# A change to a kernel

A Trainium2 kernel in Tile for eight cores. Each change is traced through the code before it is run; then its result is given, and at the end why.

## The inputs

From the reference program:

~~~python
kernel_name = 'mk_xattn_seq_d2_seqx_r8_f164f6'
~~~

The reference program's inputs, by name, type and shape, before any split over the cores:

~~~text
x: bfloat16 [8, 256, 160]
ctx_768: bfloat16 [8, 512, 96]
L0_xattn_n1_g: bfloat16 [160]
L0_xattn_n1_b: bfloat16 [160]
L0_xattn_q1: bfloat16 [160, 160]
L0_xattn_k1: bfloat16 [160, 160]
L0_xattn_v1: bfloat16 [160, 160]
L0_xattn_o1_w: bfloat16 [160, 160]
L0_xattn_o1_b: bfloat16 [160]
L0_xattn_n2_g: bfloat16 [160]
L0_xattn_n2_b: bfloat16 [160]
L0_xattn_q2: bfloat16 [160, 160]
L0_xattn_k2: bfloat16 [96, 160]
L0_xattn_v2: bfloat16 [96, 160]
L0_xattn_o2_w: bfloat16 [160, 160]
L0_xattn_o2_b: bfloat16 [160]
L0_xattn_n3_g: bfloat16 [160]
L0_xattn_n3_b: bfloat16 [160]
L0_xattn_ff_w1: bfloat16 [160, 1280]
L0_xattn_ff_b1: bfloat16 [1280]
L0_xattn_ff_w2: bfloat16 [640, 160]
L0_xattn_ff_b2: bfloat16 [160]
L1_xattn_Wq: bfloat16 [160, 160]
L1_xattn_Wk: bfloat16 [96, 160]
L1_xattn_Wv: bfloat16 [96, 160]
L1_xattn_Wq_ca: bfloat16 [4, 160]
L1_xattn_Wk_ca: bfloat16 [96, 160]
L1_xattn_Wv_ca: bfloat16 [96, 160]
L1_xattn_Wout: bfloat16 [160, 160]
L1_xattn_b_out: bfloat16 [160]
~~~

## The kernel

This version passes the check below. Parts that the changes do not touch are left out, as marked.

~~~python
from concourse import mybir
import concourse.bass as bass
BF = mybir.dt.bfloat16
F32 = mybir.dt.float32
I32 = mybir.dt.int32
ACTF = mybir.ActivationFunctionType
ALU = mybir.AluOpType
AX = mybir.AxisListType
ET = mybir.EngineType
def input_shard_spec():
    b = ("core_a", "core_b", "hbm")
    return {"x": (b, None, None), "ctx_768": (b, None, None)}
def kernel(tc, ins, outs):
    nc = tc.nc
    out = outs[0]
    L0 = lambda n: ins["L0_xattn_" + n]
    L1 = lambda n: ins["L1_xattn_" + n]
    S8 = 8.0 ** -0.5
    S20 = 20.0 ** -0.5
    G = nc.gpsimd
    V = nc.vector
    A = nc.scalar
    with (
        tc.tile_pool(name="sb", bufs=1) as sb,
        tc.tile_pool(name="pp", bufs=4) as pp,
        tc.psum_pool(name="ps", bufs=1) as psp,
    ):
        def T(name, shape, dt=BF):
            return sb.tile(shape, dt, name=name)
        cnt = [0, 0]
        def PB(bank, shape, dt=F32):
            cnt[0] += 1
            return psp.tile(shape, dt, name="b%d_%d" % (bank, cnt[0]), offset=2048 * bank)
        def MS(shape, dt=F32):
            return PB(7, shape, dt)
        def AV(shape=(128, 512), dt=F32):
            return PB(6, list(shape), dt)
        def SC():
            cnt[1] ^= 1
            return PB(3 - 3 * cnt[1], [128, 3, 512])
        def mm(o, l, r, start=True, stop=True, **kw):
            nc.tensor.matmul(o, l, r, start=start, stop=stop, **kw)
        with tc.manual_schedule(engines={ET.PE, ET.DVE, ET.Activation, ET.Pool}):
            def wload(name, src, bias=None):
                t = T(name, [81 if bias is not None else 80, 2, src.shape[1]])
                SP.dma_start(out=t[0:80], in_=src.rearrange("(k p) n -> p k n", p=80))
                if bias is not None:
                    SP.dma_start(out=t[80:81, 1, :], in_=bias.rearrange("(o n) -> o n", o=1))
                return t
            def gbload(n):
                t = T(n + "gb_b", [80, 2, 2])
                with nc.allow_non_contiguous_dma(reason="tiny"):
                    SP.dma_start(out=t[:, 0, :], in_=L0(n + "_g").rearrange("(k p) -> p k", p=80))
                    SP.dma_start(out=t[:, 1, :], in_=L0(n + "_b").rearrange("(k p) -> p k", p=80))
                return t, T(n + "gb", [80, 2, 2], F32)
            def load(name, src):
                t = T(name, list(src.shape))
                SP.dma_start(out=t[:], in_=src[:, :])
                return t
            SP = nc.sync
# ... lines 61 to 106 left out
            V.tensor_scalar(mask[:], lid[:], plf[:, 0:1], None, ALU.is_equal)
            def ln_stats(xin, n):
                st = T("st" + n, [128, 6], F32)
                mv = T("mv" + n, [128, 2], F32)
                rs = T("rs" + n, [128, 1], F32)
                V.bn_stats(st[:], xin)
                V.bn_aggr(mv[:], st[:])
                V.tensor_scalar(rs[:], mv[:, 1:2], 1e-5, None, ALU.add)
                G.tensor_tensor(rs[:], rs[:], nhalf[:], ALU.pow)
                return mv, rs
            def ln_norm(xin, n, mv, rs):
                xn = T("xn" + n, [128, 160])
                V.tensor_scalar(xn[:], xin, mv[:, 0:1], rs[:, 0:1], ALU.subtract, ALU.mult)
                return xn
            def transp80(src, pt, ident_n=128):
                for k in range(2):
                    nc.tensor.transpose(pt[:, k, :], src[:, 80 * k:80 * k + 80], ident[:ident_n, :ident_n])
            def ln_hT(xn, gb, hT, cols, banks):
                if len(banks) == 1:
                    pt = PB(banks[0], [80, 2, 128], BF)
                    ps = [pt[:, 0, :], pt[:, 1, :]]
                else:
                    ps = [PB(bk, [80, 128], BF)[:] for bk in banks]
                for k in range(2):
                    nc.tensor.transpose(ps[k], xn[:, 80 * k:80 * k + 80], ident[:])
                for k in range(2):
                    if k < len(banks) - 1:
                        A.activation(hT[0:80, k, cols], ps[k], ACTF.Identity, bias=gb[:, 1, k:k + 1], scale=gb[:, 0, k:k + 1])
                    else:
                        V.tensor_scalar(hT[0:80, k, cols], ps[k], gb[:, 0, k:k + 1], gb[:, 1, k:k + 1], ALU.mult, ALU.add)
            reps = {}
            def rep(w, name):
                r = T(name, [80, 2, 4, 32])
                G.tensor_copy(r[:], w[0:80, :, None, 128:160].to_broadcast([80, 2, 4, 32]))
                reps[id(w)] = r
            def wblk(w, k, blk):
                if blk == 0:
                    return w[0:80, k, 0:128]
                return reps[id(w)][:, k].rearrange("p a b -> p (a b)")
            def projT(ps, w, blk, hT, cols):
                for k in range(2):
                    mm(ps, wblk(w, k, blk), hT[0:80, k, cols], start=(k == 0), stop=(k == 1))
            def qmask(ps, dst):
                V.tensor_tensor(dst, ps[:, None, :].to_broadcast([128, 4, 128]),
                                mask[:, :, None].to_broadcast([128, 4, 128]), ALU.mult)
# ... lines 152 to 186 left out
            cnt[1] = 1
            def front():
                ps = MS([128, 256])
                projT(ps[:], k1, 1, h1T, slice(0, 256))
                V.tensor_copy(kT1[:, 1, :], ps[:])
                ps = AV([128, 320])
                for jt in range(2):
                    for k in range(2):
                        mm(ps[:, 160 * jt:160 * jt + 160], h1T[:, k, 128 * jt:128 * jt + 128], v1[0:80, k, :], start=(k == 0), stop=(k == 1))
                V.tensor_copy(va1[:, :, :, 0:8], ps[:].rearrange("p (t h d) -> p t h d", t=2, d=8))
            def rest1():
                for blk in range(2):
                    ps = MS([128, 128])
                    projT(ps[:], q1, blk, h1T, h1)
                    qmask(ps[:], qm1[1][:, blk])
                    yield 1
                ps = MS([128, 512])
                mm(ps[:], k2r[:].rearrange("p a b -> p (a b)"), ctxT[:])
                V.tensor_copy(kT2[:, 1, :], ps[:])
                yield 1
                for c in range(2):
                    ps = MS([128, 320])
                    for t in range(2):
                        mm(ps[:, 160 * t:160 * t + 160], ctxT[:, 128 * (2 * c + t):128 * (2 * c + t) + 128], v2[:])
                    V.tensor_copy(va2[:, 2 * c:2 * c + 2, :, 0:8], ps[:].rearrange("p (t h d) -> p t h d", t=2, d=8))
                    if c == 0:
                        yield 1
            class Att:
                def __init__(self, units, smat, avmat, scale, fin):
                    self.units, self.smat, self.avmat, self.scale, self.fin = units, smat, avmat, scale, fin
                    self.av, self.first = None, True
            tasks = []
            def spawn(gen, at=None):
                try:
                    t = [gen, next(gen), at is not None]
                    tasks.insert(len(tasks) if at is None else at, t)
                except StopIteration:
                    pass
            def step(t):
                try:
                    t[1] = next(t[0])
                except StopIteration:
                    tasks.remove(t)
            def pull():
                free, ran = True, False
                for i, t in enumerate(list(tasks)):
                    if t[1] > 0:
                        t[1] -= 1
                        if i == 0 and t[1] < 2:
                            free = False
                    elif free and not ran:
                        step(t)
                        ran = True
            def lazy(gen):
                yield 0
                yield from gen
            def finish(t):
                while t in tasks:
                    step(t)
            def finish_all():
                while tasks:
                    step(tasks[0])
            def groups_of(a):
                gs = [a.units[i:i + 3] for i in range(0, len(a.units), 3)]
                return [Group(a, us, i == len(gs) - 1) for i, us in enumerate(gs)]
            class Group:
                def __init__(self, a, us, last):
                    self.a, self.us, self.last = a, us, last
                def scores(self):
                    self.sc = SC()
                    for s, u in enumerate(self.us):
                        self.a.smat(u, self.sc[:, s, :])
                def consume(self):
                    self.p = pp.tile([128, 3, 512], BF, name="p")
                    m = len(self.us)
                    A.activation(self.p[:, 0:m, :], self.sc[:, 0:m, :], ACTF.Exp, scale=self.a.scale)
                def post(self):
                    a = self.a
                    if a.av is None:
                        a.av = AV([128, 512], F32)
                    for s, u in enumerate(self.us):
                        a.avmat(u, self.p[:, s, :], a)
                    if self.last:
                        spawn(a.fin(a.av), sum(t[2] for t in tasks))
            def stream(items, pre=None, hooks={}):
                n = len(items)
                for it in items[0:2]:
                    it.scores()
                if pre:
                    pre()
                for g, it in enumerate(items):
                    it.consume()
                    last = getattr(it, "last", False)
                    if last:
                        it.post()
                    if g + 2 < n:
                        items[g + 2].scores()
                    if not last and not (g + 1 < n and getattr(items[g + 1], "last", False)):
                        pull()
                    if not last:
                        it.post()
                    if g < n - 1:
                        pull()
                    if g in hooks:
                        hooks[g]()
            def attn8(qm, kT, va, njt, fin):
                units = []
                for kk in range(njt):
                    units += [(rg, kk, rg, 0) for rg in range(4)]
                units += [(4, jt, jt % 4, 1) for jt in range(njt)]
                def smat(u, o):
                    g, jt, rg, blk = u
                    r = slice(32 * rg, 32 * rg + 32)
                    mm(o, kT[r, blk, 128 * jt:128 * jt + 128], qm[r, blk, :, :].rearrange("p a b -> p (a b)"))
                def avmat(u, p, a):
                    g, jt, rg, blk = u
                    for lh in range(4):
                        h = 4 * g + lh
                        mm(a.av[:, 9 * h:9 * h + 9], p[:, 128 * lh:128 * lh + 128], va[:, jt, h, :],
                           start=a.first, stop=True, skip_group_check=True)
                        a.first = False
                return Att(units, smat, avmat, S8, fin)
            def norm(av, H, d, n, P=128):
                a3 = av[:P, 0:H * (d + 1)].rearrange("p (h e) -> p h e", e=d + 1)
                rl = T("rl" + n, [P, H], F32)
                V.reciprocal(rl[:], a3[:, :, d])
                o = T("on" + n, [P, H, d])
                V.tensor_tensor(o[:], a3[:, :, 0:d], rl[:, :, None].to_broadcast([P, H, d]), ALU.mult)
                return o[:].rearrange("p h e -> p (h e)")
            oTs = {}
            for n in ("10", "11", "20", "21", "30", "31"):
                oTs[n] = T("oT" + n, [81, 2, 128])
                G.memset(oTs[n][64:81, 1, :], 1.0)
            def otrans(o, n):
                pt = MS([80, 2, 128], BF)
                transp80(o, pt)
                V.tensor_copy(oTs[n][0:80], pt[:])
                return oTs[n]
            def oproj(oT, w, res, xo):
                ps = MS([128, 160])
                mm(ps[:], oT[0:80, 0, :], w[0:80, 0, :], True, False)
                mm(ps[:], oT[0:81, 1, :], w[0:81, 1, :], False, True)
                V.tensor_tensor(xo, ps[:], res, ALU.add)
            def chain(av, n, w, res, xo, gb, gbb, hT, banks):
                o = norm(av, 20, 8, n)
                yield 1
                oT = otrans(o, n)
                yield 0
                oproj(oT, w, res, xo)
                mv, rs = ln_stats(xo, n + "n")
                if gbb is not None:
                    V.tensor_copy(gb[:], gbb[:])
                yield 3
                xn = ln_norm(xo, n + "n", mv, rs)
                ln_hT(xn, gb, hT, slice(0, 128), banks)
                yield 0
            x1 = [T("x1%d" % h, [128, 160], F32) for h in range(2)]
            x2 = [T("x2%d" % h, [128, 160], F32) for h in range(2)]
            x3 = [T("x3%d" % h, [128, 160], F32) for h in range(2)]
            h2T = [T("h2T%d" % h, [80, 2, 128]) for h in range(2)]
            qm2 = [T("qm2%d" % h, [128, 2, 4, 128]) for h in range(2)]
            h3T = [T("h3T%d" % h, [81, 2, 128]) for h in range(2)]
            for h in range(2):
                G.memset(h3T[h][64:81, 1, :], 1.0)
            rep(q2, "q2r")
            chain1_ready = []
            def chain1(hf):
                def f(av):
                    yield from chain(av, "1%d" % hf, o1, x[:, hf, :], x1[hf][:], gb2, gb2b if hf == 0 else None, h2T[hf], ((7, 2), (7,))[hf])
                    for blk in range(2):
                        ps = MS([128, 128])
                        projT(ps[:], q2, blk, h2T[hf], slice(0, 128))
                        qmask(ps[:], qm2[hf][:, blk])
                        if blk == 0:
                            chain1_ready.append(hf)
                            yield 1
                return f
            def chain2(hf):
                def f(av):
                    yield from chain(av, "2%d" % hf, o2, x1[hf][:], x2[hf][:], gb3, gb3b if hf == 0 else None, h3T[hf], ((7,), (7, 5))[hf])
                return f
            spawn_rest = lambda: (front(), spawn(lazy(rest1())))
            stream([g for hf in range(2) for g in groups_of(attn8(qm1[hf], kT1, va1, 2, chain1(hf)))], pre=spawn_rest)
            while len(tasks) > 2:
                step(tasks[-1])
            while not chain1_ready:
                step(tasks[0])
            G.memset(b2z[:], 0.0)
            SP.dma_start(out=b2z[80:81, :], in_=L0("ff_b2").rearrange("(o n) -> o n", o=1))
            def gap20(w, name, rows):
                g = T(name, [rows, 8, 32])
                G.memset(g[:], 0.0)
                G.tensor_copy(g[:, :, 0:20], w[:].rearrange("p (h d) -> p h d", d=20))
                return g[:].rearrange("p h e -> p (h e)")
            kT3 = T("kT3", [128, 2, 512])
            wkg = gap20(wk, "wkg", 96)
            sel = T("sel", [80, 4, 32])
            G.memset(sel[:], 0.0)
            G.affine_select(out=sel[:], in_=sel[:], compare_op=ALU.not_equal, fill=1.0, base=0,
                            pattern=[[-20, 4], [-1, 32]], channel_multiplier=1)
            G.memset(sel[:, :, 20:32], 0.0)
            E = T("E", [96, 2, 128])
# ... lines 389 to 399 left out
            wqg = T("wqg", [128, 2, 8, 32])
            G.memset(wqg[:], 0.0)
            xg = T("xg", [128, 2, 8, 32])
            G.memset(xg[:], 0.0)
# ... lines 404 to 409 left out
            Mt = T("Mt", [80, 2, 32])
            Nt = T("Nt", [32, 160])
            wqcag = gap20(wqca, "wqcag", 4)
            caT = ctxT[:].rearrange("p (t j) -> p t j", j=128)[:, :, 127]
            def prepare():
                for blk in range(2):
                    ps = MS([128, 512])
                    mm(ps[:], wkg[:, 128 * blk:128 * blk + 128], ctxT[:])
                    V.tensor_copy(kT3[:, blk, :], ps[:])
                    yield 1
                for c in range(2):
                    ps = MS([128, 320])
                    for t in range(2):
                        mm(ps[:, 160 * t:160 * t + 160], ctxT[:, 128 * (2 * c + t):128 * (2 * c + t) + 128], wv[:])
                    V.tensor_copy(va3[:, 2 * c:2 * c + 2, :, 0:20], ps[:].rearrange("p (t h d) -> p t h d", t=2, d=20))
                    yield 1
                ps = MS([128, 320])
                for blk in range(2):
                    mm(ps[:, 160 * blk:160 * blk + 160], sel[:].rearrange("p a b -> p (a b)"), wq[:, blk, :])
                V.tensor_copy(wqg[:, :, :, 0:20], ps[:].rearrange("p (b h d) -> p b h d", b=2, d=20))
                yield 1
                ps = MS([96, 256])
                mm(ps[:], ca[:], wqcag)
                V.tensor_scalar(qcn[:].rearrange("p h e -> p (h e)"), ps[:], S20, None, ALU.mult)
                yield 1
                pt = MS([80, 2, 160], BF)
                for a in range(2):
                    for b in range(2):
                        nc.tensor.transpose(pt[:, a, 80 * b:80 * b + 80], wq[:, b, 80 * a:80 * a + 80], ident[:80, :80])
                V.tensor_copy(wqT[:], pt[:])
                yield 1
                pt = MS([128, 2, 96], BF)
                for blk in range(2):
                    nc.tensor.transpose(pt[:, blk, :], qcn[:, 4 * blk:4 * blk + 4, :].rearrange("p h e -> p (h e)"), ident[:96, :96])
                V.tensor_copy(qcT[:], pt[:])
                yield 1
                ps = MS([80, 2, 2, 4])
                for i, w in enumerate((wkca, wvca)):
                    for k in range(2):
                        mm(ps[:, i, k, :], w[:, 80 * k:80 * k + 80], caT)
                for i, dst in enumerate((kb, vb)):
                    V.tensor_tensor(dst[:], ps[:, i, :, None, :].to_broadcast([80, 2, 8, 4]),
                                    hmask[:, :, :, None].to_broadcast([80, 2, 8, 4]), ALU.mult)
                yield 1
                ps = MS([80, 512])
                for b in range(2):
                    for a in range(2):
                        mm(ps[:, 32 * b:32 * b + 32], wqT[:, a, 80 * b:80 * b + 80], kb[:, a, :, :].rearrange("p h t -> p (h t)"), start=(a == 0), stop=(a == 1))
                for a in range(2):
                    mm(ps[0:32, 64:224], vb[:, a, :, :].rearrange("p h t -> p (h t)"), wo[0:80, a, :], start=(a == 0), stop=(a == 1))
                V.tensor_scalar(Mt[:].rearrange("p a n -> p (a n)"), ps[:, 0:64], S20, None, ALU.mult)
                V.tensor_copy(Nt[:], ps[0:32, 64:224])
            FFB = ((0, 5), (1, 6), (2, 7), (3, 8), (4, 9), (5, 4), (8, 0), (9, 1), (10, 2), (11, 3))
            def ff1(hf, sc, lo, hi):
                for o, f in FFB[lo:hi]:
                    d = sc[:, o // 4, 128 * (o % 4):128 * (o % 4) + 128]
                    mm(d, w1[0:80, 0, 128 * f:128 * f + 128], h3T[hf][0:80, 0, :], True, False)
                    mm(d, w1[0:81, 1, 128 * f:128 * f + 128], h3T[hf][0:81, 1, :], False, True)
            ge = [T("ge%d" % h, [128, 640]) for h in range(2)]
            ff = [T("ff%d" % h, [128, 640]) for h in range(2)]
            def ffgelu(hf, sc):
                A.activation(ge[hf][:], sc[:].rearrange("p a b -> p (a b)")[:, 0:640], ACTF.Gelu)
            def ffmult(hf, sc):
                V.tensor_tensor(ff[hf][:, 0:512], sc[:, 2, :], ge[hf][:, 0:512], ALU.mult)
                V.tensor_tensor(ff[hf][:, 512:640], sc[:, 1, 128:256], ge[hf][:, 512:640], ALU.mult)
            xgT = T("xgT", [128, 2, 256])
            qT3 = T("qT3", [128, 2, 256])
            mnx = [T("mnx%d" % h, [96, 2, 4], F32) for h in range(2)]
            def ff2(hf):
                ps = AV([128, 160], F32)
                mm(ps[:], h3T[hf][0:81, 1, :], b2z[:], True, False)
                for f in range(5):
                    mm(ps[:], ff[hf][:, 128 * f:128 * f + 128], w2[:, f, :], start=False, stop=(f == 4))
                V.tensor_tensor(xg[:, hf, :, 0:20], ps[:].rearrange("p (h d) -> p h d", d=20),
                                x2[hf][:].rearrange("p (h d) -> p h d", d=20), ALU.add)
                return ps
            def xfinal(hf, ps):
                V.tensor_tensor(x3[hf][:], ps[:], x2[hf][:], ALU.add)
            def xtrans(hf):
                cols = slice(128 * hf, 128 * hf + 128)
                pt = MS([128, 2, 128], BF)
                for blk in range(2):
                    nc.tensor.transpose(pt[:, blk, :], xg[:, hf, 4 * blk:4 * blk + 4, :].rearrange("p h e -> p (h e)"), ident[:])
                V.tensor_copy(xgT[:, :, cols], pt[:])
            def qproj3(hf):
                cols = slice(128 * hf, 128 * hf + 128)
                ps = MS([128, 2, 128])
                for cb in range(2):
                    for rb in range(2):
                        mm(ps[:, cb, :], wqg[:, rb, 4 * cb:4 * cb + 4, :].rearrange("p h e -> p (h e)"), xgT[:, rb, cols],
                           start=(rb == 0), stop=(rb == 1))
                V.tensor_copy(qT3[:, :, cols], ps[:])
            class CaMax:
                def __init__(self, hf, before=None, after=None):
                    self.hf, self.before, self.after = hf, before, after
                def scores(self):
                    if self.before:
                        self.before()
                    cols = slice(128 * self.hf, 128 * self.hf + 128)
                    self.sc = SC()
                    self.ps = MS([96, 256])
                    for blk in range(2):
                        for lh in range(4):
                            r = slice(32 * lh, 32 * lh + 32)
                            d = self.sc[0:96, lh, 128 * blk:128 * blk + 128] if lh < 3 else self.ps[:, 128 * blk:128 * blk + 128]
                            mm(d, qcT[r, blk, :], xgT[r, blk, cols])
                    m = mnx[self.hf]
                    V.tensor_reduce(m[:, :, 0:3].rearrange("p b l -> p l b"), self.sc[0:96, :, 0:256].rearrange("p l (b j) -> p l b j", b=2),
                                    AX.X, ALU.max, negate=True)
                    V.tensor_reduce(m[:, :, 3], self.ps[:].rearrange("p (b j) -> p b j", b=2), AX.X, ALU.max, negate=True)
                    if self.after:
                        self.after()
                def consume(self):
                    pass
                def post(self):
                    pass
            scA = []
            def early_ff():
                scA.append(SC())
                ff1(0, scA[0], 0, 2)
            spawn(lazy(prepare()))
            stream([g for hf in range(2) for g in groups_of(attn8(qm2[hf], kT2, va2, 4, chain2(hf)))], hooks={12: early_ff})
            while len(tasks) > 1:
                step(tasks[-1] if not tasks[-1][2] else tasks[0])
            cB = tasks[0]
            scA = scA[0]
            ff1(0, scA, 2, 6)
            ffgelu(0, scA)
            step(cB)
            ff1(0, scA, 6, 10)
            step(cB)
            ffmult(0, scA)
            step(cB)
            ps = ff2(0)
            finish(cB)
            xfinal(0, ps)
            scB = SC()
            ff1(1, scB, 0, 6)
            ffgelu(1, scB)
            xtrans(0)
            ff1(1, scB, 6, 10)
            qproj3(0)
            ffmult(1, scB)
            CaMax(0).scores()
            ps = ff2(1)
            p2T = T("p2T", [32, 256])
            qcm = T("qcm", [128, 2, 96])
            def ca_query():
                V.tensor_tensor(qcn[:, :, 20:21], mnx[0][:].rearrange("p b l -> p (b l)")[:, :, None],
                                mnx[1][:].rearrange("p b l -> p (b l)")[:, :, None], ALU.min)
                pt = MS([128, 2, 96], BF)
                for blk in range(2):
                    nc.tensor.transpose(pt[:, blk, :], qcn[:, 4 * blk:4 * blk + 4, :].rearrange("p h e -> p (h e)"), ident[:96, :96])
                V.tensor_copy(qcm[:], pt[:])
            ca_av = []
            class CaGroup:
                def __init__(self, hs, first):
                    self.hs, self.first = hs, first
                def scores(self):
                    self.sc = SC()
                    for blk in range(2):
                        for jt in range(2):
                            for s, lh in enumerate(self.hs):
                                r = slice(32 * lh, 32 * lh + 32)
                                c = 96 * (2 * blk + jt)
                                mm(self.sc[:, s, c:c + 96], xgT[r, blk, 128 * jt:128 * jt + 128], qcm[r, blk, :])
                def consume(self):
                    m = len(self.hs)
                    self.p = pp.tile([128, 3, 512], BF, name="p")
                    A.activation(self.p[:, 0:m, 0:384], self.sc[:, 0:m, 0:384], ACTF.Exp)
                def post(self):
                    first = self.first
                    if first:
                        ca_av.append(MS([96, 512]))
                    av = ca_av[0]
                    for s, lh in enumerate(self.hs):
                        for blk in range(2):
                            h = 4 * blk + lh
                            for jt in range(2):
                                c = 96 * (2 * blk + jt)
                                mm(av[0:96, 21 * h:21 * h + 21], self.p[:, s, c:c + 96], xg[:, jt, h, 0:21],
                                   start=first, stop=True, skip_group_check=True)
                                first = False
                    if not self.first:
                        spawn(ca_tail(), 0)
            def ca_tail():
                c1 = norm(ca_av[0], 8, 20, "ca", 96)
                yield 0
                pt = MS([80, 2, 96], BF)
                transp80(c1, pt, 96)
                c1T = T("c1T", [80, 2, 96])
                V.tensor_copy(c1T[:], pt[:])
                yield 0
                p2s = MS([96, 8, 4])
                for k in range(2):
                    mm(p2s[:].rearrange("p h t -> p (h t)"), c1T[:, k, :], Mt[:, k, :], start=(k == 0), stop=(k == 1))
                mx = T("mx", [96, 8], F32)
                V.tensor_reduce(mx[:], p2s[:], AX.X, ALU.max)
                sd = T("sd", [96, 8, 4], F32)
                V.tensor_tensor(sd[:], p2s[:], mx[:, :, None].to_broadcast([96, 8, 4]), ALU.subtract)
                pe = T("pe", [96, 8, 4], F32)
                A.activation(pe[:], sd[:], ACTF.Exp)
                sm = T("sm", [96, 8], F32)
                V.tensor_reduce(sm[:], pe[:], AX.X, ALU.add)
                rsm = T("rsm", [96, 8], F32)
                V.reciprocal(rsm[:], sm[:])
                p2 = T("p2", [96, 8, 4])
                V.tensor_tensor(p2[:], pe[:], rsm[:, :, None].to_broadcast([96, 8, 4]), ALU.mult)
                yield 1
                pq = MS([32, 256])
                mm(pq[:], p2[:].rearrange("p h t -> p (h t)"), E[:].rearrange("p h j -> p (h j)"))
                V.tensor_copy(p2T[:], pq[:])
            mine = T("mine", [128, 2, 160])
            def attn20(hf, fin):
                cols = slice(128 * hf, 128 * hf + 128)
                def smat(h, o):
                    r = slice(32 * (h % 4), 32 * (h % 4) + 32)
                    for jt in range(4):
                        mm(o[:, 128 * jt:128 * jt + 128], kT3[r, h // 4, 128 * jt:128 * jt + 128], qT3[r, h // 4, cols])
                def avmat(h, p, a):
                    for jt in range(4):
                        mm(a.av[:, 21 * h:21 * h + 21], p[0:127, 128 * jt:128 * jt + 128], va3[0:127, jt, h, :],
                           start=a.first, stop=True, skip_group_check=True)
                        a.first = False
                return Att(list(range(8)), smat, avmat, S20, fin)
            def fin3(hf):
                def f(av):
                    o = norm(av, 8, 20, "3%d" % hf)
                    yield 0
                    oT = otrans(o, "3%d" % hf)
                    yield 0
                    if hf == 0:
                        oproj(oT, wo, x3[0][:], x3[0][:])
                    else:
                        po = MS([128, 160])
                        mm(po[:], oT[0:80, 0, :], wo[0:80, 0, :], True, False)
                        mm(po[:], oT[0:81, 1, :], wo[0:81, 1, :], False, False)
                        mm(po[:], p2T[:, 128:256], Nt[:], False, True)
                        V.tensor_tensor(mine[:, 1, :], po[:], x3[1][:], ALU.add)
                return f
            gA, gB = [groups_of(attn20(hf, fin3(hf))) for hf in range(2)]
            smax = CaMax(1, lambda: (xtrans(1), xfinal(1, ps)), lambda: qproj3(1))
            c0, c1 = CaGroup((0, 1, 2), True), CaGroup((3,), False)
            c0s = c0.scores
            c0.scores = lambda: (ca_query(), c0s())
            stream([gA[0], smax, gA[1], gA[2], c0, c1] + gB)
            while len(tasks) > 1:
                step(tasks[-1])
            pa = AV([128, 160], F32)
            mm(pa[:], p2T[:, 0:128], Nt[:])
            V.tensor_tensor(mine[:, 0, :], pa[:], x3[0][:], ALU.add)
            finish_all()
        every = T("every", [128, 8, 320])
        with tc.collective(replica_groups=[list(range(8))], shared_outs=[every[:]], sems=1) as cc:
            (recv,) = cc.sems
            inc = cc.remote_dma_broadcast_einops(every[:], mine[:].rearrange("p h d -> p (h d)"), remote_sem=recv,
                                                 repeat="R p f -> S p R f")
            cc.wait_inc(recv, inc, acquire=[every[:]])
        nc.sync.dma_start(out=out[:, :, :].rearrange("r (p h) d -> p r (h d)", h=2), in_=every[:])
~~~

## The check

Each version is built for the chip and then run in the instruction-level simulator with its race detector on. The run must end, and the outputs must be finite and agree with the reference within bounds. A version can fail by a data race, a semaphore race, a deadlock, NaN or inf, wrong values, a read of memory that it has not written, or a refusal by the build. The simulator fills memory that was never written with NaN and refuses most reads of bytes that still belong to an earlier tile. Tile gives a tile its slot at its first write; tiles of one tag take their slots in the order in which the code first writes them, while other ready work may be reordered; a deadlock over slots is found when the kernel is built.

## Change 1, to the kernel above

~~~diff
--- before.py
+++ after.py
@@ -285,7 +285,7 @@
                         pull()
                     if not last:
                         it.post()
-                    if g < n - 1:
+                    if g < n - 1 and not (getattr(items[g + 1], "last", False)):
                         pull()
                     if g in hooks:
                         hooks[g]()
@@ -313,64 +313,7 @@
                 o = T("on" + n, [P, H, d])
                 V.tensor_tensor(o[:], a3[:, :, 0:d], rl[:, :, None].to_broadcast([P, H, d]), ALU.mult)
                 return o[:].rearrange("p h e -> p (h e)")
-            oTs = {}
-            for n in ("10", "11", "20", "21", "30", "31"):
-                oTs[n] = T("oT" + n, [81, 2, 128])
-                G.memset(oTs[n][64:81, 1, :], 1.0)
-            def otrans(o, n):
-                pt = MS([80, 2, 128], BF)
-                transp80(o, pt)
-                V.tensor_copy(oTs[n][0:80], pt[:])
-                return oTs[n]
-            def oproj(oT, w, res, xo):
-                ps = MS([128, 160])
-                mm(ps[:], oT[0:80, 0, :], w[0:80, 0, :], True, False)
-                mm(ps[:], oT[0:81, 1, :], w[0:81, 1, :], False, True)
-                V.tensor_tensor(xo, ps[:], res, ALU.add)
-            def chain(av, n, w, res, xo, gb, gbb, hT, banks):
-                o = norm(av, 20, 8, n)
-                yield 1
-                oT = otrans(o, n)
-                yield 0
-                oproj(oT, w, res, xo)
-                mv, rs = ln_stats(xo, n + "n")
-                if gbb is not None:
-                    V.tensor_copy(gb[:], gbb[:])
-                yield 3
-                xn = ln_norm(xo, n + "n", mv, rs)
-                ln_hT(xn, gb, hT, slice(0, 128), banks)
-                yield 0
-            x1 = [T("x1%d" % h, [128, 160], F32) for h in range(2)]
-            x2 = [T("x2%d" % h, [128, 160], F32) for h in range(2)]
-            x3 = [T("x3%d" % h, [128, 160], F32) for h in range(2)]
-            h2T = [T("h2T%d" % h, [80, 2, 128]) for h in range(2)]
-            qm2 = [T("qm2%d" % h, [128, 2, 4, 128]) for h in range(2)]
-            h3T = [T("h3T%d" % h, [81, 2, 128]) for h in range(2)]
-            for h in range(2):
-                G.memset(h3T[h][64:81, 1, :], 1.0)
             rep(q2, "q2r")
-            chain1_ready = []
-            def chain1(hf):
-                def f(av):
-                    yield from chain(av, "1%d" % hf, o1, x[:, hf, :], x1[hf][:], gb2, gb2b if hf == 0 else None, h2T[hf], ((7, 2), (7,))[hf])
-                    for blk in range(2):
-                        ps = MS([128, 128])
-                        projT(ps[:], q2, blk, h2T[hf], slice(0, 128))
-                        qmask(ps[:], qm2[hf][:, blk])
-                        if blk == 0:
-                            chain1_ready.append(hf)
-                            yield 1
-                return f
-            def chain2(hf):
-                def f(av):
-                    yield from chain(av, "2%d" % hf, o2, x1[hf][:], x2[hf][:], gb3, gb3b if hf == 0 else None, h3T[hf], ((7,), (7, 5))[hf])
-                return f
-            spawn_rest = lambda: (front(), spawn(lazy(rest1())))
-            stream([g for hf in range(2) for g in groups_of(attn8(qm1[hf], kT1, va1, 2, chain1(hf)))], pre=spawn_rest)
-            while len(tasks) > 2:
-                step(tasks[-1])
-            while not chain1_ready:
-                step(tasks[0])
             G.memset(b2z[:], 0.0)
             SP.dma_start(out=b2z[80:81, :], in_=L0("ff_b2").rearrange("(o n) -> o n", o=1))
             def gap20(w, name, rows):
@@ -411,23 +354,83 @@
             Nt = T("Nt", [32, 160])
             wqcag = gap20(wqca, "wqcag", 4)
             caT = ctxT[:].rearrange("p (t j) -> p t j", j=128)[:, :, 127]
+            oTs = {}
+            for n in ("10", "11", "20", "21", "30", "31"):
+                oTs[n] = T("oT" + n, [81, 2, 128])
+                G.memset(oTs[n][64:81, 1, :], 1.0)
+            def otrans(o, n):
+                pt = MS([80, 2, 128], BF)
+                transp80(o, pt)
+                V.tensor_copy(oTs[n][0:80], pt[:])
+                return oTs[n]
+            def oproj(oT, w, res, xo):
+                ps = MS([128, 160])
+                mm(ps[:], oT[0:80, 0, :], w[0:80, 0, :], True, False)
+                mm(ps[:], oT[0:81, 1, :], w[0:81, 1, :], False, True)
+                V.tensor_tensor(xo, ps[:], res, ALU.add)
+            def chain(av, n, w, res, xo, gb, gbb, hT, banks, lazily=False):
+                if lazily:
+                    yield 0
+                o = norm(av, 20, 8, n)
+                yield 1
+                oT = otrans(o, n)
+                yield 0
+                oproj(oT, w, res, xo)
+                mv, rs = ln_stats(xo, n + "n")
+                if gbb is not None:
+                    V.tensor_copy(gb[:], gbb[:])
+                yield 3
+                xn = ln_norm(xo, n + "n", mv, rs)
+                ln_hT(xn, gb, hT, slice(0, 128), banks)
+                yield 0
+            x1 = [T("x1%d" % h, [128, 160], F32) for h in range(2)]
+            x2 = [T("x2%d" % h, [128, 160], F32) for h in range(2)]
+            x3 = [T("x3%d" % h, [128, 160], F32) for h in range(2)]
+            h2T = [T("h2T%d" % h, [80, 2, 128]) for h in range(2)]
+            qm2 = [T("qm2%d" % h, [128, 2, 4, 128]) for h in range(2)]
+            h3T = [T("h3T%d" % h, [81, 2, 128]) for h in range(2)]
+            for h in range(2):
+                G.memset(h3T[h][64:81, 1, :], 1.0)
+            chain1_ready = []
+            def chain1(hf):
+                def f(av):
+                    yield from chain(av, "1%d" % hf, o1, x[:, hf, :], x1[hf][:], gb2, gb2b if hf == 0 else None, h2T[hf], ((7, 2), (7,))[hf], hf == 1)
+                    for blk in range(2):
+                        ps = MS([128, 128])
+                        projT(ps[:], q2, blk, h2T[hf], slice(0, 128))
+                        qmask(ps[:], qm2[hf][:, blk])
+                        if blk == 0:
+                            chain1_ready.append(hf)
+                            yield 1
+                return f
+            def chain2(hf):
+                def f(av):
+                    yield from chain(av, "2%d" % hf, o2, x1[hf][:], x2[hf][:], gb3, gb3b if hf == 0 else None, h3T[hf], ((7,), (7, 5))[hf])
+                return f
+            spawn_rest = lambda: (front(), spawn(lazy(rest1())))
+            stream([g for hf in range(2) for g in groups_of(attn8(qm1[hf], kT1, va1, 2, chain1(hf)))], pre=spawn_rest)
+            cA, cB = [t for t in tasks if t[2]]
+            for t in [t for t in tasks if not t[2]]:
+                finish(t)
+            pks = [PB(b, [128, 512]) for b in (0, 1)]
+            pvs = [PB(b, [128, 320]) for b in (3, 4)]
+            pw = PB(5, [128, 320])
+            for blk in range(2):
+                mm(pks[blk][:], wkg[:, 128 * blk:128 * blk + 128], ctxT[:])
+            for t in range(4):
+                mm(pvs[t // 2][:, 160 * (t % 2):160 * (t % 2) + 160], ctxT[:, 128 * t:128 * t + 128], wv[:])
+            for blk in range(2):
+                A.copy(kT3[:, blk, :], pks[blk][:])
+            A.copy(va3[:, 0:2, :, 0:20], pvs[0][:].rearrange("p (t h d) -> p t h d", t=2, d=20))
+            step(cA)
+            A.copy(va3[:, 2:4, :, 0:20], pvs[1][:].rearrange("p (t h d) -> p t h d", t=2, d=20))
+            for blk in range(2):
+                mm(pw[:, 160 * blk:160 * blk + 160], sel[:].rearrange("p a b -> p (a b)"), wq[:, blk, :])
+            A.copy(wqg[:, :, :, 0:20], pw[:].rearrange("p (b h d) -> p b h d", b=2, d=20))
+            step(cA)
+            step(cB)
+            cnt[1] = 0
             def prepare():
-                for blk in range(2):
-                    ps = MS([128, 512])
-                    mm(ps[:], wkg[:, 128 * blk:128 * blk + 128], ctxT[:])
-                    V.tensor_copy(kT3[:, blk, :], ps[:])
-                    yield 1
-                for c in range(2):
-                    ps = MS([128, 320])
-                    for t in range(2):
-                        mm(ps[:, 160 * t:160 * t + 160], ctxT[:, 128 * (2 * c + t):128 * (2 * c + t) + 128], wv[:])
-                    V.tensor_copy(va3[:, 2 * c:2 * c + 2, :, 0:20], ps[:].rearrange("p (t h d) -> p t h d", t=2, d=20))
-                    yield 1
-                ps = MS([128, 320])
-                for blk in range(2):
-                    mm(ps[:, 160 * blk:160 * blk + 160], sel[:].rearrange("p a b -> p (a b)"), wq[:, blk, :])
-                V.tensor_copy(wqg[:, :, :, 0:20], ps[:].rearrange("p (b h d) -> p b h d", b=2, d=20))
-                yield 1
                 ps = MS([96, 256])
                 mm(ps[:], ca[:], wqcag)
                 V.tensor_scalar(qcn[:].rearrange("p h e -> p (h e)"), ps[:], S20, None, ALU.mult)
@@ -459,38 +462,42 @@
                     mm(ps[0:32, 64:224], vb[:, a, :, :].rearrange("p h t -> p (h t)"), wo[0:80, a, :], start=(a == 0), stop=(a == 1))
                 V.tensor_scalar(Mt[:].rearrange("p a n -> p (a n)"), ps[:, 0:64], S20, None, ALU.mult)
                 V.tensor_copy(Nt[:], ps[0:32, 64:224])
-            FFB = ((0, 5), (1, 6), (2, 7), (3, 8), (4, 9), (5, 4), (8, 0), (9, 1), (10, 2), (11, 3))
-            def ff1(hf, sc, lo, hi):
-                for o, f in FFB[lo:hi]:
-                    d = sc[:, o // 4, 128 * (o % 4):128 * (o % 4) + 128]
-                    mm(d, w1[0:80, 0, 128 * f:128 * f + 128], h3T[hf][0:80, 0, :], True, False)
-                    mm(d, w1[0:81, 1, 128 * f:128 * f + 128], h3T[hf][0:81, 1, :], False, True)
-            ge = [T("ge%d" % h, [128, 640]) for h in range(2)]
-            ff = [T("ff%d" % h, [128, 640]) for h in range(2)]
-            def ffgelu(hf, sc):
-                A.activation(ge[hf][:], sc[:].rearrange("p a b -> p (a b)")[:, 0:640], ACTF.Gelu)
-            def ffmult(hf, sc):
-                V.tensor_tensor(ff[hf][:, 0:512], sc[:, 2, :], ge[hf][:, 0:512], ALU.mult)
-                V.tensor_tensor(ff[hf][:, 512:640], sc[:, 1, 128:256], ge[hf][:, 512:640], ALU.mult)
+            class FF1:
+                def __init__(self, hf, bank):
+                    self.hf, self.g, self.a = hf, PB(bank, [128, 2, 512]), PB(bank + 2, [128, 512])
+                    self.ge, self.ff = T("ge%d" % hf, [128, 640]), T("ff%d" % hf, [128, 640])
+                def mms(self, lo, hi):
+                    gf = self.g[:].rearrange("p a b -> p (a b)")
+                    for i in range(lo, hi):
+                        f = (5, 6, 7, 8, 9, 4, 0, 1, 2, 3)[i]
+                        d = gf[:, 128 * i:128 * i + 128] if i < 6 else self.a[:, 128 * (i - 6):128 * (i - 6) + 128]
+                        h = h3T[self.hf]
+                        mm(d, w1[0:80, 0, 128 * f:128 * f + 128], h[0:80, 0, :], True, False)
+                        mm(d, w1[0:81, 1, 128 * f:128 * f + 128], h[0:81, 1, :], False, True)
+                def gelu(self):
+                    A.activation(self.ge[:], self.g[:].rearrange("p a b -> p (a b)")[:, 0:640], ACTF.Gelu)
+                def mult(self):
+                    V.tensor_tensor(self.ff[:, 0:512], self.a[:], self.ge[:, 0:512], ALU.mult)
+                    V.tensor_tensor(self.ff[:, 512:640], self.g[:, 1, 128:256], self.ge[:, 512:640], ALU.mult)
             xgT = T("xgT", [128, 2, 256])
             qT3 = T("qT3", [128, 2, 256])
             mnx = [T("mnx%d" % h, [96, 2, 4], F32) for h in range(2)]
-            def ff2(hf):
+            def ff2(hf, ff):
                 ps = AV([128, 160], F32)
                 mm(ps[:], h3T[hf][0:81, 1, :], b2z[:], True, False)
                 for f in range(5):
-                    mm(ps[:], ff[hf][:, 128 * f:128 * f + 128], w2[:, f, :], start=False, stop=(f == 4))
+                    mm(ps[:], ff[:, 128 * f:128 * f + 128], w2[:, f, :], start=False, stop=(f == 4))
                 V.tensor_tensor(xg[:, hf, :, 0:20], ps[:].rearrange("p (h d) -> p h d", d=20),
                                 x2[hf][:].rearrange("p (h d) -> p h d", d=20), ALU.add)
                 return ps
             def xfinal(hf, ps):
                 V.tensor_tensor(x3[hf][:], ps[:], x2[hf][:], ALU.add)
-            def xtrans(hf):
+            def xtrans(hf, bank=7):
                 cols = slice(128 * hf, 128 * hf + 128)
-                pt = MS([128, 2, 128], BF)
+                pt = PB(bank, [128, 2, 128], BF)
                 for blk in range(2):
                     nc.tensor.transpose(pt[:, blk, :], xg[:, hf, 4 * blk:4 * blk + 4, :].rearrange("p h e -> p (h e)"), ident[:])
-                V.tensor_copy(xgT[:, :, cols], pt[:])
+                (A.copy if hf == 0 else V.tensor_copy)(xgT[:, :, cols], pt[:])
             def qproj3(hf):
                 cols = slice(128 * hf, 128 * hf + 128)
                 ps = MS([128, 2, 128])
@@ -500,58 +507,61 @@
                            start=(rb == 0), stop=(rb == 1))
                 V.tensor_copy(qT3[:, :, cols], ps[:])
             class CaMax:
-                def __init__(self, hf, before=None, after=None):
-                    self.hf, self.before, self.after = hf, before, after
+                def __init__(self, hf, banks, before=None, after=None):
+                    self.hf, self.banks, self.before, self.after = hf, banks, before, after
                 def scores(self):
                     if self.before:
                         self.before()
                     cols = slice(128 * self.hf, 128 * self.hf + 128)
-                    self.sc = SC()
-                    self.ps = MS([96, 256])
+                    sc = PB(self.banks[0], [128, 3, 512])
+                    ps = PB(self.banks[1], [96, 256])
                     for blk in range(2):
                         for lh in range(4):
                             r = slice(32 * lh, 32 * lh + 32)
-                            d = self.sc[0:96, lh, 128 * blk:128 * blk + 128] if lh < 3 else self.ps[:, 128 * blk:128 * blk + 128]
+                            d = sc[0:96, lh, 128 * blk:128 * blk + 128] if lh < 3 else ps[:, 128 * blk:128 * blk + 128]
                             mm(d, qcT[r, blk, :], xgT[r, blk, cols])
                     m = mnx[self.hf]
-                    V.tensor_reduce(m[:, :, 0:3].rearrange("p b l -> p l b"), self.sc[0:96, :, 0:256].rearrange("p l (b j) -> p l b j", b=2),
+                    V.tensor_reduce(m[:, :, 0:3].rearrange("p b l -> p l b"), sc[0:96, :, 0:256].rearrange("p l (b j) -> p l b j", b=2),
                                     AX.X, ALU.max, negate=True)
-                    V.tensor_reduce(m[:, :, 3], self.ps[:].rearrange("p (b j) -> p b j", b=2), AX.X, ALU.max, negate=True)
+                    V.tensor_reduce(m[:, :, 3], ps[:].rearrange("p (b j) -> p b j", b=2), AX.X, ALU.max, negate=True)
                     if self.after:
                         self.after()
                 def consume(self):
-                    pass
+                    cnt[1] ^= 1
                 def post(self):
                     pass
-            scA = []
+            fA = []
             def early_ff():
-                scA.append(SC())
-                ff1(0, scA[0], 0, 2)
+                fA.append(FF1(0, 3 - 3 * (1 - cnt[1])))
+                fA[0].mms(0, 2)
             spawn(lazy(prepare()))
             stream([g for hf in range(2) for g in groups_of(attn8(qm2[hf], kT2, va2, 4, chain2(hf)))], hooks={12: early_ff})
-            while len(tasks) > 1:
-                step(tasks[-1] if not tasks[-1][2] else tasks[0])
+            for t in [t for t in tasks if not t[2]]:
+                finish(t)
             cB = tasks[0]
-            scA = scA[0]
-            ff1(0, scA, 2, 6)
-            ffgelu(0, scA)
+            fA = fA[0]
+            lo = 3 - 3 * (1 - cnt[1])
+            fA.mms(2, 6)
+            fA.gelu()
             step(cB)
-            ff1(0, scA, 6, 10)
+            fA.mms(6, 10)
             step(cB)
-            ffmult(0, scA)
+            fA.mult()
             step(cB)
-            ps = ff2(0)
+            ps = ff2(0, fA.ff)
+            xfinal(0, ps)
             finish(cB)
-            xfinal(0, ps)
-            scB = SC()
-            ff1(1, scB, 0, 6)
-            ffgelu(1, scB)
-            xtrans(0)
-            ff1(1, scB, 6, 10)
+            xtrans(0, lo)
+            fB = FF1(1, 3 - lo)
+            fB.mms(0, 3)
+            CaMax(0, (lo, 6)).scores()
             qproj3(0)
-            ffmult(1, scB)
-            CaMax(0).scores()
-            ps = ff2(1)
+            fB.mms(3, 6)
+            fB.gelu()
+            fB.mms(6, 10)
+            fB.mult()
+            ps = ff2(1, fB.ff)
+            cnt[1] = (0 if lo == 0 else 1)
             p2T = T("p2T", [32, 256])
             qcm = T("qcm", [128, 2, 96])
             def ca_query():
@@ -648,7 +658,7 @@
                         V.tensor_tensor(mine[:, 1, :], po[:], x3[1][:], ALU.add)
                 return f
             gA, gB = [groups_of(attn20(hf, fin3(hf))) for hf in range(2)]
-            smax = CaMax(1, lambda: (xtrans(1), xfinal(1, ps)), lambda: qproj3(1))
+            smax = CaMax(1, (3 - lo, 7), lambda: (xtrans(1), xfinal(1, ps)), lambda: qproj3(1))
             c0, c1 = CaGroup((0, 1, 2), True), CaGroup((3,), False)
             c0s = c0.scores
             c0.scores = lambda: (ca_query(), c0s())
~~~

### Trace

1. The hunks in order.
- `stream`: the second `pull()` now also requires that `items[g + 1]` is not `last`.
- The `oTs`/`otrans`/`chain`/`chain1` block and the first `stream` move below `gap20`, `wkg`, `sel`, `wqcag`. `chain` gains `lazily`, which is true for `chain1(1)`.
- After stream 1, new PSUM tiles: `pks` in banks 0 and 1, `pvs` in 3 and 4, `pw` in 5, evacuated by `A.copy` into `kT3`, `va3`, `wqg`. `cnt[1] = 0` follows, and `prepare` loses five of its steps.
- `FF1` replaces `ff1`/`ffgelu`/`ffmult`, with `g` in banks b, b+1 and `a` in bank b+2. `xtrans` takes a bank and uses `A.copy` for half 0.
- `CaMax` takes explicit banks and toggles `cnt[1]` in `consume`. The code between streams 2 and 3 is reordered.
- `smax` gets banks (3, 7) when `lo` is 0.

2. Stream 1 has 10 units per half, so groups of 3, 3, 3, 1 and 8 items; `last` is at g=3 and g=7. `cnt[1] = 1` puts g0 in bank 3, g1 in bank 0, and so on to g7 in bank 0. Are both blocks of `qm1[1]` written before `scores()` of g4, issued at g=2? `rest1` runs block 0 at g=0's first pull, counts down at the second, and runs block 1 at g=1's first pull. It closes there.

3. Continuing stream 1: g=2 now has no pull. g=3 spawns `chain1(0)` (norm, delay 1), and its pull counts that down. g=4 runs `otrans` and `oproj` (yield 3). g=5 runs the `kT2` step of `rest1`. g=6 has no pull. g=7 spawns `chain1(1)` lazily, with norm not yet run. So `cA, cB = [t for t in tasks if t[2]]` finds exactly two entries, and `finish(t)` completes `rest1`.

4. New PSUM tiles: g6 and g7 are consumed, so banks 0 to 5 are free. `ln_hT` in `step(cA)` uses 7 and 2, which `pks` does not cover. `A.copy` reads fp32 PSUM and writes SBUF, which the Trainium skill's PSUM page allows ScalarE to do. `step(cB)` runs the delayed norm on bank 6 before stream 2's first `AV`. These accesses close.

5. Stream 2 has 20 units per half, 7 groups each, 14 items; `last` is at 6 and 13. After `cnt[1] = 0`, even items use bank 0 and odd items bank 3. `cA` writes `qm2[0][:, 1]` at g=0's second pull; group 5 is scored at g=3. `cB` runs `otrans` and `oproj` at g=1, `ln_hT` at g=3, and `qm2[1]` block 0 at g=4's first pull; group 7 is scored at g=5, after that. Block 1 comes at g=6's pull; group 12 is scored at g=10. `chain2(0)` reaches `ln_hT` at g=9's second pull, before the hook at 12 reads `h3T[0]`. The operands close.

6. `early_ff`: 14 toggles leave `cnt[1]` at 0, so the bank is 3 - 3 = 0. Item 12 used bank 0 and is consumed. `lo` is 0. In `FF1` the order 5..9, 4, 0..3 puts gates in `gf[:, 0:640]`, block 4 at 640:768 (`g[:, 1, 128:256]`), and blocks 0..3 in `a`. The products pair 0 with 5 up to 4 with 9, as before.

7. Between the streams: `xtrans(0, 0)` takes bank 0 after `fA.mult`. `fB` takes 3 to 5 after `ln_hT` used bank 5. `CaMax(0, (0, 6))` takes bank 6 after `xfinal(0, ps)`, and `ff2(1)` takes it again after the reduces. Four row tiles write four different banks (0, 1, 2, 6), which respects the Trainium skill's PSUM rule on row tiles. It closes.

8. Stream 3 items: 0 `gA[0]`, 1 `smax`, 2 `gA[1]`, 3 `gA[2]` (last), 4 `c0`, 5 `c1`, 6 `gB[0]`, 7 `gB[1]`, 8 `gB[2]` (last). Does the toggle collide? `gA[0]` takes bank 0 (`cnt[1]` = 1). At g=0 `gA[1]` takes bank 3 (`cnt[1]` = 0). At g=1 `smax.consume` makes it 1, and `gA[2]` makes it 0: bank 3 again, while `gA[1]` is consumed only at g=2. The PE must then wait for ACT's Exp on `gA[1]`. That Exp needs only earlier PE work and a `p` buffer whose readers are earlier still, so no engine cycle appears. This is a stall if the slot waits for release; how the builder treats the inversion is not printed.

9. Who writes `p2T`, and when? Only the final step of `ca_tail`: `V.tensor_copy(p2T[:], pq[:])`. `fin3(0)` is spawned at g=3, runs `otrans` at g=3's pull and `oproj` at g=4's first pull, and is gone. `c1.post` at g=5 does `spawn(ca_tail(), 0)`: norm, yield 0. The g=5 second pull runs the `c1T` step (`gB[0]` is not last). The g=6 first pull runs the `p2s`..`p2` step, yield 1. The g=6 second pull counts 1 to 0.

10. At g=7 `items[8].last` is true. The first pull was always skipped there. The second pull, which used to run `pq` and write `p2T`, is now barred by `and not (getattr(items[g + 1], "last", False))`. At g=8 there is no pull, and `post` spawns `fin3(1)` at index sum(t[2]) = 1. So `tasks` is [`ca_tail`, `fin3(1)`].

11. Does the code after the stream rescue it? `while len(tasks) > 1: step(tasks[-1])` steps `fin3(1)`, the last entry: first `otrans`, then `mm(po[:], p2T[:, 128:256], Nt[:], False, True)`. `fin3(1)` ends and the length is 1. Next comes `mm(pa[:], p2T[:, 0:128], Nt[:])`. Only then does `finish_all()` run `ca_tail` and write `p2T`. Both matmuls read a tile with no earlier write. In the old code `ca_tail` ended at g=7, so the loop had nothing to step; the old count agrees.

12. Can ordering repair it? The write comes later in the code, and dependences follow code order, so it is a write after read. PE also issues the `pq` matmul after both reads under `manual_schedule`. Nothing else writes `p2T`.

13. Ranking: the read of unwritten `p2T` is certain on every schedule. The bank 3 reuse of step 8 is only a possible trouble, though earlier in the stream. The forecast is a read of memory never written, caused by the lost pull before the last group.

Verdict before the run: it reads memory that it has not written, or goes out of bounds (chance of passing: 4 in 100).

### Result

The version read memory that it had not written, or went out of bounds.

~~~text
concourse.bass_interp.WorkerFailure: Worker process crashed during simulation: 1 (exit code 1), 2 (exit code 1), 3 (exit code 1), 4 (exit code 1), 5 (exit code 1), 6 (exit code 1), 7 (exit code 1), 8 (exit code 1)
Worker 1 raised RuntimeError: Attempt to read data for sbuf tensor p2T_981 (id: 149) accessed memory that's uninitialized
(The other workers' errors are in this exception's `raised`, and on stderr.)
~~~

## Trying a fix

Steps 9 to 11 found this fault: `p2T_981` is the tile `p2T`, read before `ca_tail` writes it. A repair must finish `ca_tail` first. Draining from `tasks[0]` does so and keeps the change's new rule for `pull()`.

~~~diff
--- before.py
+++ after.py
@@ -665,5 +665,5 @@
             stream([gA[0], smax, gA[1], gA[2], c0, c1] + gB)
             while len(tasks) > 1:
-                step(tasks[-1])
+                step(tasks[0])
             pa = AV([128, 160], F32)
             mm(pa[:], p2T[:, 0:128], Nt[:])
~~~

With `[ca_tail, fin3(1)]` left, one step of `tasks[0]` writes `p2T` and ends `ca_tail`. Then `pa` reads it, and `finish_all()` runs `fin3(1)`, which reads it too. The norm of `fin3(1)` already ran at its spawn, so `pa` may take bank 6. The bank 3 reuse of step 8 waits for the Exp on `gA[1]` and closes no cycle. A race or wrong value hidden behind the crash is the remaining risk. Chance of passing: 90 in 100.

The patched version passed the check.

The run confirms that stepping `tasks[0]` puts the write of `p2T` before both reads, and that no second fault hid behind the crash; it was not run on a chip. The patch cures the fault and keeps the rule in `pull()`'s caller. The `fin3(1)` transpose again follows `pq` and `pa` in code order, as it did before change 1. Draining `ca_tail` just before the old loop would serve as well.

## Why change 1 failed

The rule is that a tile's write must come before its reads in code order; a later write is only a write after the reads. It comes from the code's order of emission, and the message confirms the unwritten read. Before the change, the second pull at g=7 ended `ca_tail`, so the drain loop found only `fin3(1)`. A chip would be harmed too: the code multiplies whatever bytes lie in the tile into both halves of `mine`.

The trace in hindsight. The forecast was right. Steps 9 to 11 decided it, by counting the pulls left for `ca_tail` and the order of the final loops; those counts hold. Step 8's closing doubt, how the builder takes the bank 3 inversion, is settled: where tiles placed by offset overlap, their first writes keep program order and each waits for the last use of the tiles written earlier on its bytes, so the scores of `gA[2]` wait for the Exp on `gA[1]`. The failing version reached simulation, and the patched version passed with the same item order. Step 8 left that point open rather than resting on it.

To carry over. When a change removes a turn from a hand-made task scheduler, recount the turns each pending task still gets, and check that the drain after the stream runs the producer before any code that reads its tile.
